# A change to a kernel

A Trainium2 kernel in raw Bass for eight cores. Each change is traced through the code before it is run; then its result is given, and at the end why.

## The inputs

From the reference program:

~~~python
kernel_name = 'mk_recurrent_d1_jaxref_1024_c9a68d'
def setup_inputs(seed: int = 0):
    np.random.seed(seed)
    _w = jnp.asarray
    def _L0_attn_setup():
        import jax, jax.numpy as jnp
        import numpy as np
        B, L, E, H, G, W, D = (2, 4096, 1024, 16, 2, 256, 64)
        def _rope(q, k, sin, cos):
            qe, qo = (q[..., ::2], q[..., 1::2])
            ke, ko = (k[..., ::2], k[..., 1::2])
            q_rot = jnp.concatenate([qe * cos - qo * sin, qe * sin + qo * cos], axis=-1)
            k_rot = jnp.concatenate([ke * cos - ko * sin, ke * sin + ko * cos], axis=-1)
            return (q_rot, k_rot)
        key = jax.random.key(seed)
        ks = jax.random.split(key, 8)
        kv_dim = E // (H // G)
        s = 0.02
        return {'x': jax.random.normal(ks[0], (B, L, E), jnp.float32), 'Wq1': jax.random.normal(ks[1], (E, E), jnp.float32) * s, 'Wq2': jax.random.normal(ks[2], (E, E), jnp.float32) * s, 'Wk1': jax.random.normal(ks[3], (E, kv_dim), jnp.float32) * s, 'Wk2': jax.random.normal(ks[4], (E, kv_dim), jnp.float32) * s, 'Wv': jax.random.normal(ks[5], (E, kv_dim), jnp.float32) * s, 'Wout': jax.random.normal(ks[6], (E, E), jnp.float32) * s, 'bout': jnp.zeros((E,), jnp.float32), 'lq1': jnp.full((D,), 0.1, jnp.float32), 'lk1': jnp.full((D,), 0.1, jnp.float32), 'lq2': jnp.full((D,), -0.1, jnp.float32), 'lk2': jnp.full((D,), -0.1, jnp.float32)}
    _L0_attn_in = _L0_attn_setup()
    def _L0_ffn_setup():
        import jax, jax.numpy as jnp
        import numpy as np
        DIM = 1024
        HIDDEN = 3072
        SCALE = 1.0 / 127.0
        def _dequant(w_int, dtype):
            return w_int.astype(dtype) * jnp.asarray(SCALE, dtype)
        key = jax.random.key(seed)
        k_x, k_g, k_u, k_d = jax.random.split(key, 4)
        x = jax.random.normal(k_x, (4, 2048, DIM), dtype=jnp.float32)
        w_gate = jax.random.randint(k_g, (HIDDEN, DIM), -127, 128, dtype=jnp.int32)
        w_up = jax.random.randint(k_u, (HIDDEN, DIM), -127, 128, dtype=jnp.int32)
        w_down = jax.random.randint(k_d, (DIM, HIDDEN), -127, 128, dtype=jnp.int32)
        return {'x': x, 'w_gate': w_gate, 'w_up': w_up, 'w_down': w_down}
    _L0_ffn_in = _L0_ffn_setup()
    _d = {
        "L0_attn_x": _L0_attn_in["x"],
        "L0_attn_Wq1": _L0_attn_in["Wq1"],
        "L0_attn_Wq2": _L0_attn_in["Wq2"],
        "L0_attn_Wk1": _L0_attn_in["Wk1"],
        "L0_attn_Wk2": _L0_attn_in["Wk2"],
        "L0_attn_Wv": _L0_attn_in["Wv"],
        "L0_attn_Wout": _L0_attn_in["Wout"],
        "L0_attn_bout": _L0_attn_in["bout"],
        "L0_attn_lq1": _L0_attn_in["lq1"],
        "L0_attn_lk1": _L0_attn_in["lk1"],
        "L0_attn_lq2": _L0_attn_in["lq2"],
        "L0_attn_lk2": _L0_attn_in["lk2"],
        "L0_ffn_w_gate": _L0_ffn_in["w_gate"],
        "L0_ffn_w_up": _L0_ffn_in["w_up"],
        "L0_ffn_w_down": _L0_ffn_in["w_down"],
    }
    _x0 = _d["L0_attn_x"]
    _d["L0_attn_x"] = jax.random.normal(jax.random.fold_in(jax.random.key(seed), 1), (2, 16384, 1024), dtype=_x0.dtype)
    del _x0
    return _d
~~~

## The kernel

This version passes the check below. Parts that the changes do not touch are left out, as marked.

~~~python
import numpy as np
from contextlib import ExitStack
import concourse.bass as bass
import concourse.mybir as mybir
from concourse.bass_utils import run_bass_kernel_spmd
F32 = mybir.dt.float32
BF16 = mybir.dt.bfloat16
I32 = mybir.dt.int32
AF = mybir.ActivationFunctionType
ALU = mybir.AluOpType
AX = mybir.AxisListType
B, L, E, H, G, W, D = 2, 16384, 1024, 16, 2, 256, 64
HID = 3072
NCORE = 8
QPC = 4096
NW = 16
AW = 2176
ACH = AW // 128
HT = 512
NH = QPC // HT
NGRP = NH // 2
EPS = 1e-5
INV127 = 1.0 / 127.0
C_GATE = 0.5 * INV127
C_DOWN = 0.25 * INV127 ** 3
TB = [(0, 512), (512, 512), (1024, 512), (1536, 512), (2048, 128)]
NTB = len(TB)
NCK = ACH + 8
NPS = 8
PAIRS = [(0, p) for p in range(5)] + [(1, p) for p in range(5)]
PAIRS += [(tb, p) for p in range(5, 9) for tb in (0, 1)]
PAIRS += [(tb, p) for tb in (2, 4, 3) for p in range(9)]
NPP = len(PAIRS)
assert NPP % 2 == 1
IDX = {pair: pp for pp, pair in enumerate(PAIRS)}
ORDER = [*range(12), 16, 17, 18, 19, 12, 13, 14, 15, 20, 21, 22, 23, 24]
SLOT = dict(zip(range(4, NCK), [1, 3, 4, 4, 8, 9, 10, 11, 13, 14, 15, 16, 19, 21, 23, 25, 26, 36, 38, 40, 42]))
NEED = [max(ORDER.index(c) for c in range(t0 // 128, (t0 + tn) // 128)) + 1 for t0, tn in TB]
WQ_AT = {1: 3, 4: 4, 6: 5, 8: 6, 10: 7}
VALUES_AT = {16: 0, 18: 1, 26: 2, 35: 4, 44: 3}
VALUE_ORDER = list(VALUES_AT.values())
EVICT_V_AFTER = {14: 0, 15: 1, 19: 2, 20: 4}
STORE_Q_AT = {10: (0, 0), 11: (1, 0), 18: (0, 1), 19: (1, 1), 24: (2, 0), 28: (2, 1), 33: (4, 0), 37: (4, 1), 42: (3, 0)}
CAST_WD_AT = {7: 0, 12: 1, 17: 2, 22: 3, 27: 4, 31: 5, 35: 6}
NWB = 3
NWD = 3
def by_step(f, items):
    at = {}
    for i in items:
        at.setdefault(f(i), []).append(i)
    return at
XT_AT = by_step(lambda i: SLOT[i], range(4, NCK))
STATS_AT = by_step(lambda i: i - 5 if i < 8 else SLOT[i] - 4, range(5, NCK))
SHIFT_AT = by_step(lambda i: i - 4 if i < 8 else SLOT[i] - 3, range(5, NCK))
LOADX_AT = by_step(lambda i: max(SLOT[i - 4] - 1, 0), range(8, NCK))
NM = 48
ND = 16
SPG = NM + ND
NST = SPG * NGRP
NU = 256
NJ = 8 * NH
NEND = NST + 3
NA = 3
NG = 6
NX = 4
NPT = 44
UNITS = []
for _s in range(NST):
    _u = sum(map(len, UNITS))
    UNITS.append(list(range(_u, min(_u + (2 if NM <= _s < SPG else 1), NU))))
assert sum(map(len, UNITS)) == NU
STEP_OF = {u: s for s, us in enumerate(UNITS) for u in us}
def _core_tables(qq):
    inv = np.exp(np.arange(0, D, 2, dtype=np.float64) * (-np.log(10000.0) / D))
    pos = (2048 * qq + np.arange(AW, dtype=np.float64))[None, :]
    ang = np.tile(inv, 4)[:, None] * pos
    return np.cos(ang).astype(np.float32), np.sin(ang).astype(np.float32)
def is_m(s):
    return s < NST and s % SPG < NM
def m_index(s):
    return (s // SPG) * NM + s % SPG
def d_index(s):
    return (s // SPG) * ND + s % SPG - NM
def m_step(i):
    return (i // NM) * SPG + i % NM
def d_step(dd):
    return (dd // ND) * SPG + NM + dd % ND
def recip_step(v):
    return STEP_OF[2 * v + 1] + 1
def combine_step(u):
    r = recip_step(u // 2)
    return r + 2 if u % 2 and not NM <= r + 1 <= SPG + 1 else r + 1
def value_step(qd):
    return combine_step(4 * qd + 3) + 2
RECIP_AT = by_step(recip_step, range(NU // 2))
COMBINE_AT = by_step(combine_step, range(NU))
VALUE_AT = {value_step(qd): qd for qd in range(NU // 4)}
OUT_STEP = []
for _j in range(NJ):
    OUT_STEP.append(max(d_step(_j), value_step(8 * (_j // 8) + 7) + 1, OUT_STEP[-1] + 1 if _j else 0))
OUT_AT = {s: j for j, s in enumerate(OUT_STEP)}
assert len(VALUE_AT) == NU // 4 and max(OUT_STEP) < NST
EARLY_AT = {4 + 5 * c: c for c in range(8)}
XN_AT = {NM + c: c for c in range(8)}
LATE_AT = {SPG * g + 45 + 2 * c: 8 * g + c for g in range(1, NGRP - 1) for c in range(8)}
XLOAD_AT = {**EARLY_AT, **LATE_AT}
STAT_AT = {**{s + 3: c for s, c in EARLY_AT.items()}, **{s + 1: c for s, c in LATE_AT.items()}}
NORM_AT = {**{s + 4: c for s, c in EARLY_AT.items()}, **{s + 2: c for s, c in LATE_AT.items()}}
TURN_AT = by_step(combine_step, range(NPT))
SHARED = []
for _s in range(NEND):
    SHARED += [("tr", u) for u in TURN_AT.get(_s, [])]
    SHARED += [("op", OUT_AT[_s])] if _s in OUT_AT else []
    SHARED += [("av", VALUE_AT[_s])] if _s in VALUE_AT else []
DOWN_TILE = [ct if half % 2 == 0 else 7 - ct for half in range(NH) for ct in range(8)]
LOADS = []
BUF_OF = []
# ... lines 118 to 120 left out
for _d, _ct in enumerate(DOWN_TILE):
    if _ct in _held:
        _b = _held.index(_ct)
    else:
        _b = _last.index(min(_last)) if None not in _held else _held.index(None)
        LOADS.append((_d, _b, _last[_b]))
        _held[_b] = _ct
# ... lines 128 to 130 left out
LOAD_AT = {}
for _d, _b, _free in LOADS:
    LOAD_AT.setdefault(d_step(_free) + 1 if _free >= 0 else 24 + 6 * _b, []).append((_d, _b, _free))
TURN = {use: n for n, use in enumerate(SHARED)}
Q_AT = {STEP_OF[16 * (b - 2) + 8] + 2: b for b in range(2, ACH)}
def build_nc():
    nc = bass.Bass("TRN2", target_bir_lowering=False)
    ap = lambda name, shape, dt, kind: nc.dram_tensor(name, shape, dt, kind=kind).ap()
# ... lines 139 to 157 left out
    with ExitStack() as ctx:
        sb = lambda n, s, d: ctx.enter_context(nc.sbuf_tensor(n, s, d))
        mksem = lambda n: ctx.enter_context(nc.semaphore(n))
        ident_sb = sb("ident_sb", [128, 128], BF16)
        zbias = sb("zbias", [128, 1], F32)
        epsb = sb("epsb", [128, 1], F32)
        mhalf = sb("mhalf", [128, 1], F32)
        bcol = sb("bcol", [128, 8], F32)
        lamt = sb("lamt", [128, 8], F32)
# ... lines 167 to 181 left out
        def cast_wd(e, ct):
            e.dma_start(out=scr_wd[ct * 128:(ct + 1) * 128, :],
                        in_=wd_i[ct * 128:(ct + 1) * 128, :]).then_inc(s_pd[ct], 16)
        def load_q(e, b):
            for part in range(2):
                e.wait_ge(s_qs[min(b // 4, NTB - 1)][part], 16 * 2)
            for hh in range(2):
                for half in range(2):
                    r0 = hh * 64 + half * 32
                    e.dma_start(out=q_sb[b % 2][r0:r0 + 32].rearrange("p i b s t -> p i (b s t)"),
                                in_=scr_q[b, half].rearrange("(i h r) x -> h r i x", i=2, h=2)[hh]
                                ).then_inc(s_qb[b % 2], 16)
        s_lv = mksem("s_lv")
        s_lm = mksem("s_lm")
        s_lr = mksem("s_lr")
        s_lb = mksem("s_lb")
        s_le = mksem("s_le")
        s_lc = mksem("s_lc")
        s_bo = mksem("s_bo")
        s_xa = [mksem(f"s_xa{i}") for i in range(4)]
        s_tab = [mksem(f"s_tab{i}") for i in range(NTB)]
        s_wk = mksem("s_wk")
        s_wks = mksem("s_wks")
        s_wq = [mksem(f"s_wq{i}") for i in range(NPS)]
        s_wv = mksem("s_wv")
        s_ast = mksem("s_ast")
        s_amv = mksem("s_amv")
        s_ave = mksem("s_ave")
        s_ars = mksem("s_ars")
        s_abi = mksem("s_abi")
        s_axe = mksem("s_axe")
        s_axt = mksem("s_axt")
        s_axv = mksem("s_axv")
        s_pj = mksem("s_pj")
        s_r1 = mksem("s_r1")
        s_r2 = mksem("s_r2")
        s_q1 = mksem("s_q1")
        s_q2 = mksem("s_q2")
        s_pv = mksem("s_pv")
        s_vv = mksem("s_vv")
        with ExitStack() as c1:
            sb1 = lambda n, s, d: c1.enter_context(nc.sbuf_tensor(n, s, d))
            ps1 = lambda n, s, d: c1.enter_context(nc.psum_tensor(n, s, d))
            rst = [[sb1(f"rst{i}{h}", [128, 4, NPS, 128], BF16) for h in range(2)] for i in range(2)]
            rst += [rst[0], rst[1], [sb1(f"rst4{h}", [128, 1, NPS, 128], BF16) for h in range(2)]]
            kst = [sb1(f"kst{h}", [128, AW], BF16) for h in range(2)]
            ones1 = sb1("ones1", [1, 128], F32)
            wk_sb = sb1("wk_sb", [128, 8, 256], BF16)
            wv_sb = sb1("wv_sb", [128, 8, 128], BF16)
            wq_sb = sb1("wq_sb", [128, NPS, 8, 256], BF16)
            cos_sb = [sb1(f"cos_sb{i}", [128, TB[i][1]], F32) for i in range(NTB)]
            sin_sb = [sb1(f"sin_sb{i}", [128, TB[i][1]], F32) for i in range(NTB)]
            xa_f32 = [sb1(f"xa_f32_{i}", [128, E], F32) for i in range(4)]
            xa_tm = [sb1(f"xa_tm{i}", [128, E], BF16) for i in range(2)]
            xna_fm = [sb1(f"xna_fm{i}", [128, 8, 512], BF16) for i in range(3)]
            xna_fm += [xna_fm[0], sb1("xna_fm4", [128, 8, 128], BF16)]
            rt = [sb1(f"rt{i}", [128, 512], F32) for i in range(4)]
            bnb = sb1("bnb", [128, 2, 12], F32)
            mvb = sb1("mvb", [128, NCK, 2], F32)
            ve = sb1("ve", [128, NCK], F32)
            rstd = sb1("rstd", [128, NCK], F32)
            abias = sb1("abias", [128, NCK], F32)
            lv_sb = sb1("lv_sb", [1, 256], F32)
            dots = sb1("dots", [1, 130], F32)
            bo_sb = sb1("bo_sb", [128, 8], F32)
            ps_e, ps_o, ps_x = [None] * 2, [None] * 2, [None] * 2
            ps_e[1] = ps1("ps_e1", [128, 512], F32)
            ps_x[1] = ps1("ps_x1", [128, 8, 128], BF16)
            ps_e[0] = ps1("ps_e0", [128, 512], F32)
            ps_o[1] = ps1("ps_o1", [128, 512], F32)
            ps_x[0] = ps1("ps_x0", [128, 8, 128], BF16)
            ps_o[0] = ps1("ps_o0", [128, 512], F32)
            ps_v = ps1("ps_v", [128, 512], F32)
            ps_lam = ps1("ps_lam", [128, 2], F32)
            def chunk_src(i):
                c = ORDER[i]
                if c < ACH:
                    return x_attn[c * 128:(c + 1) * 128, :]
                return x_ffn[(c - ACH) * 128:(c - ACH + 1) * 128, :]
            def chunk_dst(i):
                c = ORDER[i]
                j = c % 4 if c < ACH else c - ACH
                buf = xna_fm[c // 4] if c < ACH else xn_fm
                return buf[:, :, j * 128:j * 128 + 128]
            def project_gpsimd(e):
                e.dma_start(out=ident_sb[:], in_=iden).then_inc(s_iden, 16)
                def load_wq(t):
                    e.dma_start(out=wq_sb[:, t].rearrange("p k n -> p (k n)"),
                                in_=wq_f[t * 128:(t + 1) * 128, :]).then_inc(s_wq[t], 16)
                def rsqrt(i):
                    e.wait_ge(s_amv, i + 1)
                    e.tensor_tensor(ve[:, i:i + 1], mvb[:, i, 1:2], epsb[:], ALU.add).then_inc(s_ave, 1)
                    e.wait_ge(s_ave, i + 1)
                    e.tensor_tensor(rstd[:, i:i + 1], ve[:, i:i + 1], mhalf[:],
                                    ALU.pow).then_inc(s_ars, 1)
                e.wait_ge(s_const, 1)
                rsqrt(0)
                e.dma_start(out=wk_sb[:].rearrange("p k n -> p (k n)"), in_=wk_f).then_inc(s_wk, 16)
                rsqrt(1)
                rsqrt(2)
                load_wq(0)
                rsqrt(3)
                load_wq(1)
                rsqrt(4)
                load_wq(2)
                for pp in range(NPP):
                    tb, p = PAIRS[pp]
                    t0, tn = TB[tb]
                    if pp in WQ_AT:
                        load_wq(WQ_AT[pp])
                    if pp == 5:
                        e.dma_start(out=wv_sb[:].rearrange("p k n -> p (k n)"), in_=wv_f).then_inc(s_wv, 16)
                    if pp == 9:
                        e.wait_ge(s_bo, 16)
                        e.tensor_scalar(bcol[:], bo_sb[:], C_DOWN, None, ALU.mult).then_inc(s_bc, 1)
                    if pp in CAST_WD_AT:
                        cast_wd(e, CAST_WD_AT[pp])
                    if pp in (39, 41, 43):
                        m = (pp - 39) // 2
                        e.dma_start(out=wgut[m][:].rearrange("p k n -> p (k n)"),
                                    in_=wgu_i[m * 128:(m + 1) * 128, :]).then_inc(s_cv[m], 16)
                    if p == 0:
                        d1, d2 = kst[0][:, t0:t0 + tn], kst[1][:, t0:t0 + tn]
                        cut = lambda a: a[:, 0:tn]
                    else:
                        d1 = rst[tb][0][:, 0:tn // 128, p - 1, :]
                        d2 = rst[tb][1][:, 0:tn // 128, p - 1, :]
                        cut = lambda a: a[:, 0:tn].rearrange("p (j t) -> p j t", t=128)
                        if tb in (2, 3) and p % 4 == 1:
                            e.wait_ge(s_qs[tb - 2][p // 4], 16 * 2)
                    e.wait_ge(s_r1, pp + 1)
                    e.tensor_tensor(d1, cut(rt[0]), cut(rt[1]), ALU.subtract).then_inc(s_q1, 1)
                    e.wait_ge(s_r2, pp + 1)
                    e.tensor_tensor(d2, cut(rt[2]), cut(rt[3]), ALU.add).then_inc(s_q2, 1)
                    for i in STATS_AT.get(pp, []):
                        rsqrt(i)
            def project_sync(e):
                def load_x(i):
                    if i >= 4:
                        e.wait_ge(s_axe, i - 3)
                    e.dma_start(out=xa_f32[i % 4][:], in_=chunk_src(i)).then_inc(s_xa[i % 4], 16)
                def load_tab(tb):
                    t0, tn = TB[tb]
                    e.dma_start(out=cos_sb[tb][:], in_=tcos[:, t0:t0 + tn]).then_inc(s_tab[tb], 16)
                    e.dma_start(out=sin_sb[tb][:], in_=tsin[:, t0:t0 + tn]).then_inc(s_tab[tb], 16)
                def store_q(tb, part):
                    b0, n = TB[tb][0] // 128, TB[tb][1] // 128
                    e.wait_ge(s_q1, IDX[tb, 4 * part + 4] + 1)
                    e.wait_ge(s_q2, IDX[tb, 4 * part + 4] + 1)
                    for half in range(2):
                        e.dma_start(out=scr_q[b0:b0 + n, half].rearrange("j r (a t) -> r j a t", t=128)
                                    [:, :, 4 * part:4 * part + 4],
                                    in_=rst[tb][half][:, 0:n, 4 * part:4 * part + 4, :]).then_inc(s_qs[tb][part], 16)
                def copy_k(part, t0, t1, last):
                    e.wait_ge(s_q1, last + 1)
                    e.wait_ge(s_q2, last + 1)
                    for half in range(2):
                        for i in range(4):
                            br, g = divmod(i, 2)
                            r0 = g * 64 + half * 32
                            e.dma_start(out=k_sb[br][r0:r0 + 32, t0:t1],
                                        in_=kst[half][32 * i:32 * i + 32, t0:t1]).then_inc(s_kc[part], 16)
                for i in range(4):
                    load_x(i)
                load_tab(0)
                for i in range(4, 8):
                    load_x(i)
                load_tab(1)
                e.dma_start(out=bo_sb[:], in_=bout).then_inc(s_bo, 16)
                e.dma_start(out=lv_sb[:], in_=lvec).then_inc(s_lv, 16)
                for pp in range(NPP):
                    for i in LOADX_AT.get(pp, []):
                        load_x(i)
                    if pp in (9, 11, 22):
                        load_tab({9: 2, 11: 4, 22: 3}[pp])
                    if pp in STORE_Q_AT:
                        store_q(*STORE_Q_AT[pp])
                    if pp == 21:
                        copy_k(0, 0, 1536, IDX[2, 0])
                    if pp == 23:
                        for b in range(2):
                            load_q(e, b)
                    if pp == 39:
                        copy_k(1, 1536, AW, IDX[3, 0])
                for i in range(2):
                    e.wait_ge(s_kc[i], 16 * 8)
                    for tb in (2, 4):
                        e.wait_ge(s_qs[tb][i], 16 * 2)
                store_q(3, 1)
            def project_tensor(e):
                def transposes(i):
                    e.wait_ge(s_axe, i + 1)
                    if i >= 2:
                        e.wait_ge(s_axv, i - 1)
                    for k in range(8):
                        ins = e.transpose(ps_x[i % 2][:, k, :], xa_tm[i % 2][:, k * 128:(k + 1) * 128],
                                          ident_sb[:])
                        if k == 7:
                            ins.then_inc(s_axt, 1)
                def pair(pp):
# ... lines 382 to 392 left out
                    for half, ps in ((0, ps_e), (1, ps_o)):
                        for k in range(8):
                            w = wk_sb[:, k, half * 128:half * 128 + 128] if p == 0 else \
                                wq_sb[:, p - 1, k, half * 128:half * 128 + 128]
                            ins = e.matmul(ps[pp % 2][:, 0:tn], w, xna_fm[tb][:, k, 0:tn],
# ... lines 398 to 400 left out
                def values(tb):
                    vi = VALUE_ORDER.index(tb)
                    if vi == 0:
                        e.wait_ge(s_wv, 16)
                    else:
                        e.wait_ge(s_vv, vi)
                    nj = TB[tb][1] // 128
                    for j in range(nj):
                        for k in range(8):
                            ins = e.matmul(ps_v[:, j * 128:(j + 1) * 128],
                                           xna_fm[tb][:, k, j * 128:(j + 1) * 128], wv_sb[:, k, :],
                                           start=(k == 0), stop=(k == 7))
                            if j == nj - 1 and k == 7:
                                ins.then_inc(s_pv, 1)
# ... lines 415 to 417 left out
                for pp in range(NPP):
                    pair(pp)
                    for i in XT_AT.get(pp, []):
                        transposes(i)
                    if pp in VALUES_AT:
                        values(VALUES_AT[pp])
                    if pp == 16:
                        e.wait_ge(s_lr, 1)
                        e.matmul(ps_lam[:], ones1[:], dots[:, 128:130],
                                 start=True, stop=True).then_inc(s_lb, 1)
            def project_vector(e):
                def stats(i):
                    buf = xa_f32[i % 4]
                    e.wait_ge(s_xa[i % 4], 16 * (i // 4 + 1))
                    e.bn_stats(bnb[:, i % 2, 0:6], buf[:, 0:512])
                    e.bn_stats(bnb[:, i % 2, 6:12], buf[:, 512:1024]).then_inc(s_ast, 1)
                    e.wait_ge(s_ast, i + 1)
                    e.bn_aggr(mvb[:, i, :], bnb[:, i % 2, :]).then_inc(s_amv, 1)
                def shift(i):
                    e.wait_ge(s_ars, i + 1)
                    e.scalar_tensor_tensor(abias[:, i:i + 1], mvb[:, i, 0:1], -1.0, rstd[:, i:i + 1],
                                           ALU.mult, ALU.mult).then_inc(s_abi, 1)
                def rope(pp):
                    tb, p = PAIRS[pp]
# ... lines 442 to 448 left out
                    pe, po = ps_e[pp % 2][:, 0:tn], ps_o[pp % 2][:, 0:tn]
                    e.tensor_tensor(rt[0][:, 0:tn], pe, cs, ALU.mult)
                    e.tensor_tensor(rt[1][:, 0:tn], po, sn, ALU.mult).then_inc(s_r1, 1)
                    if pp >= 1:
                        e.wait_ge(s_q2, pp)
                    e.tensor_tensor(rt[2][:, 0:tn], pe, sn, ALU.mult)
                    e.tensor_tensor(rt[3][:, 0:tn], po, cs, ALU.mult).then_inc(s_r2, 1)
                e.memset(zbias[:], 0.0)
                e.memset(epsb[:], EPS)
                e.memset(mhalf[:], -0.5)
                e.memset(lamc[:], 1.0)
                e.memset(ones1[:], 1.0).then_inc(s_const, 1)
                def evict_x(i):
                    e.wait_ge(s_axt, i + 1)
                    e.tensor_copy(chunk_dst(i), ps_x[i % 2][:]).then_inc(s_axv, 1)
# ... lines 464 to 471 left out
                e.wait_ge(s_wk, 16)
                e.tensor_scalar(wk_sb[:], wk_sb[:], 0.125, None, ALU.mult).then_inc(s_wks, 1)
                evict_x(3)
                stats(4)
                shift(4)
                for pp in range(NPP):
                    rope(pp)
                    for i in SHIFT_AT.get(pp, []):
                        shift(i)
                    for i in STATS_AT.get(pp, []):
                        stats(i)
                    if pp == 7:
                        e.wait_ge(s_lv, 16)
                        e.tensor_tensor(dots[:, 0:64], lv_sb[:, 0:64], lv_sb[:, 64:128], ALU.mult)
                        e.tensor_tensor(dots[:, 64:128], lv_sb[:, 128:192], lv_sb[:, 192:256],
                                        ALU.mult).then_inc(s_lm, 1)
                        e.wait_ge(s_lm, 1)
                        e.tensor_reduce(dots[:, 128:129], dots[:, 0:64], AX.X, ALU.add)
                        e.tensor_reduce(dots[:, 129:130], dots[:, 64:128], AX.X, ALU.add).then_inc(s_lr, 1)
                    if pp == 22:
                        e.wait_ge(s_le, 1)
                        e.tensor_tensor(lamt[:, 4:5], lamt[:, 2:3], lamt[:, 3:4],
                                        ALU.subtract).then_inc(s_lc, 1)
                        e.wait_ge(s_lc, 1)
                        e.tensor_scalar(lamt[:, 5:6], lamt[:, 4:5], 0.8, None, ALU.add).then_inc(s_lc, 1)
                        e.wait_ge(s_lc, 2)
                        e.tensor_scalar(lamt[:, 6:7], lamt[:, 5:6], 0.1, 0.9,
                                        ALU.max, ALU.min).then_inc(s_lc, 1)
                        e.wait_ge(s_lc, 3)
                        for i in range(4):
                            ins = e.tensor_scalar(lamc[:, 2 * i + 1:2 * i + 2], lamt[:, 6:7], -1.0, None,
                                                  ALU.mult)
                            if i == 3:
                                ins.then_inc(s_lamc, 1)
            def project_scalar(e):
                def normalise(i):
                    e.wait_ge(s_xa[i % 4], 16 * (i // 4 + 1))
                    e.wait_ge(s_abi, i + 1)
                    if i >= 2:
                        e.wait_ge(s_axt, i - 1)
                    e.activation(xa_tm[i % 2][:], xa_f32[i % 4][:], AF.Identity,
                                 bias=abias[:, i:i + 1], scale=rstd[:, i:i + 1]).then_inc(s_axe, 1)
                def evict_x(i):
                    e.wait_ge(s_axt, i + 1)
                    e.activation(chunk_dst(i), ps_x[i % 2][:], AF.Identity,
                                 bias=zbias[:], scale=1.0).then_inc(s_axv, 1)
                def evict_v(tb):
                    b0, n = TB[tb][0] // 128, TB[tb][1] // 128
                    e.wait_ge(s_pv, VALUE_ORDER.index(tb) + 1)
                    e.activation(v_tm[:, b0:b0 + n, :].rearrange("p j d -> p (j d)"),
                                 ps_v[:, 0:n * 128], AF.Identity, bias=zbias[:], scale=1.0).then_inc(s_vv, 1)
                e.wait_ge(s_const, 1)
                for i in range(NCK + 1):
                    if i < NCK:
                        normalise(i)
                    if i - 1 >= 4 and i != 8:
                        evict_x(i - 1)
                    if i == 7:
                        evict_x(7)
                    if i - 1 in EVICT_V_AFTER:
                        evict_v(EVICT_V_AFTER[i - 1])
                    if i - 1 == 14:
                        e.wait_ge(s_lb, 1)
                        e.activation(lamt[:, 2:4], ps_lam[:], AF.Exp,
                                     bias=zbias[:], scale=1.0).then_inc(s_le, 1)
                evict_v(3)
        s_w = [mksem(f"s_w{i}") for i in range(NWB)]
        s_cs = [mksem(f"s_cs{i}") for i in range(NWB)]
        s_wd = [mksem(f"s_wd{i}") for i in range(NWD)]
        s_wo = mksem("s_wo")
        s_x = mksem("s_x")
        s_xw = [mksem(f"s_xw{i}") for i in range(NX)]
        s_out = [mksem(f"s_out{i}") for i in range(NX)]
        s_st = mksem("s_st")
        s_mv = mksem("s_mv")
        s_ve = mksem("s_ve")
        s_rd = mksem("s_rd")
        s_bi = mksem("s_bi")
# ... lines 550 to 573 left out
        with ExitStack() as c2:
            sb2 = lambda n, s, d: c2.enter_context(nc.sbuf_tensor(n, s, d))
            ps2 = lambda n, s, d: c2.enter_context(nc.psum_tensor(n, s, d))
# ... lines 577 to 601 left out
            def gate_use(i):
                return (i // NM) * (2 * NM + ND) + 2 * (i % NM)
            def down_use(dd):
                return (dd // ND) * (2 * NM + ND) + 2 * NM + dd % ND
            def tile_rows(t, j):
                r0 = (j // 8 * 8 + DOWN_TILE[j]) * 128
                return t[r0:r0 + 128, :]
            def half_of(ap3, hf):
                return ap3[:, hf * HT:(hf + 1) * HT]
            def main_gpsimd(e):
                def cast_tile(w):
                    e.wait_ge(s_up, 2 * (w - NWB) + 2)
                    e.wait_ge(s_cs[w % NWB], 16 * ((w - NWB) // NWB + 1))
                    e.dma_start(out=wgut[w % NWB][:].rearrange("p k n -> p (k n)"),
                                in_=wgu_i[w * 128:(w + 1) * 128, :]).then_inc(s_cv[w], 16)
                def rsqrt(c):
                    e.wait_ge(s_mv, c + 1)
                    e.tensor_tensor(ve2[:], mvb2[:, 1:2], epsb[:], ALU.add).then_inc(s_ve, 1)
                    e.wait_ge(s_ve, c + 1)
                    if c >= 1:
                        e.wait_ge(s_xe, c)
                    e.tensor_tensor(rstd2[:], ve2[:], mhalf[:], ALU.pow).then_inc(s_rd, 1)
                def signs(v):
                    e.wait_ge(s_rz, v + 1)
                    if v == 0:
                        e.wait_ge(s_lamc, 1)
                    e.tensor_tensor(rl[:, v % 4, :], rz[:, v % 4, :], lamc[:], ALU.mult).then_inc(s_rl, 1)
                def scale(u):
                    e.wait_ge(s_rl, u // 2 + 1)
                    i = 4 * (u % 2)
                    p4 = p_sb[u % 4][:].rearrange("p h b k -> p (h b) k")
                    e.tensor_tensor(p4, p4, rl[:, (u // 2) % 4, i:i + 4].unsqueeze(2).to_broadcast([128, 4, 256]),
                                    ALU.mult).then_inc(s_sc, 1)
                def add_x(j):
                    e.wait_ge(s_pr, j + 1)
                    e.wait_ge(s_xw[j % NX], 16 * (j // NX + 1))
                    e.tensor_tensor(xw[j % NX][:], xw[j % NX][:], g_sb[j % NG][:], ALU.add).then_inc(s_os, 1)
                e.wait_ge(s_vv, NTB)
                for s in range(NEND):
# ... lines 641 to 647 left out
                    if s in (11, 17, 23, 29):
                        k = (s - 11) // 3
                        e.dma_start(out=wout_sb[:, k:k + 2, :],
                                    in_=wout[128 * k:128 * k + 256, :].rearrange("(k p) n -> p k n", p=128)
                                    ).then_inc(s_wo, 16)
                    for v in RECIP_AT.get(s, []):
                        signs(v)
                        scale(2 * v)
# ... lines 656 to 661 left out
                def store_tile(w):
                    e.wait_ge(s_cv[w], 16)
                    e.dma_start(out=scr_gu[w * 128:(w + 1) * 128, :],
                                in_=wgut[w % NWB][:].rearrange("p k n -> p (k n)")).then_inc(s_cs[w % NWB], 16)
                def load_tile(w):
                    m = w % 24
                    e.wait_ge(s_up, 2 * (w - NWB) + 2)
                    if w < 24 + NWB:
                        e.wait_ge(s_cs[w % NWB], 16 * (24 // NWB))
                    e.dma_start(out=wgut[w % NWB][:].rearrange("p k n -> p (k n)"),
                                in_=scr_gu[m * 128:(m + 1) * 128, :]).then_inc(s_w[w % NWB], 16)
                def load_down(dd, b, free):
                    ct = DOWN_TILE[dd]
                    if dd < 8:
                        e.wait_ge(s_pd[ct], 16)
                    if free >= 0:
                        e.wait_ge(s_ga, d_step(free) + 1)
                    e.dma_start(out=wd_sb[b][:].rearrange("p k n -> p (k n)"),
                                in_=scr_wd[ct * 128:(ct + 1) * 128, :]).then_inc(s_wd[b], 16)
                def load_xw(j):
                    if j >= NX:
                        e.wait_ge(s_out[j % NX], 16 * (j // NX))
                    e.dma_start(out=xw[j % NX][:], in_=tile_rows(x_res, j)).then_inc(s_xw[j % NX], 16)
                def transpose_d(u):
                    qd, c = divmod(u, 4)
                    e.wait_ge(s_A, u + 1)
                    if c == 0:
                        e.wait_ge(s_av, qd - 1)
                    e.dma_start_transpose(out=dT_sb[qd % 2][:, c],
                                          in_=d_sb[c][:].rearrange("p h k -> p (h k)")).then_inc(s_dt[c], 16)
                def store_xn(c):
                    e.wait_ge(s_xe, c + 1)
                    e.dma_start(out=scr_xn[c * 128:(c + 1) * 128, :], in_=xn_tm[:]).then_inc(s_xs, 16)
                def transpose_x(c, rows):
                    if c % 8 == 0:
                        e.wait_ge(s_up, NM * (c // 8 + 1))
                    e.dma_start_transpose(out=xn_fm[:, :, (c % 8) * 128:(c % 8 + 1) * 128],
                                          in_=rows).then_inc(s_xv, 16)
                def store(j):
                    if j == NJ - 1:
                        e.wait_ge(s_ol, 1)
                    else:
                        e.wait_ge(s_os, j + 1)
                    e.dma_start(out=tile_rows(out, j), in_=xw[j % NX][:]).then_inc(s_out[j % NX], 16)
# ... lines 706 to 747 left out
            def main_tensor(e):
                def scores(u):
# ... lines 750 to 752 left out
                    if u == 0:
                        e.wait_ge(s_r2, NPP - 1)
                        e.wait_ge(s_axv, NCK)
                    if u == 1:
                        e.wait_ge(s_r2, NPP)
# ... lines 758 to 772 left out
                def bank_free(use):
                    w = use - 3
                    if w < 0:
                        return
                    grp, r = divmod(w, 2 * NM + ND)
                    if r >= 2 * NM:
                        e.wait_ge(s_u, d_step(grp * ND + r - 2 * NM) + 1)
                    elif r % 2 == 0:
                        e.wait_ge(s_u, m_step(grp * NM + r // 2) + 1)
                    else:
                        e.wait_ge(s_h, grp * NM + r // 2 + 1)
# ... lines 784 to 798 left out
                def up(i):
                    w, hf = divmod(i, 2)
                    bank_free(gate_use(i) + 1)
                    for k in range(8):
                        ins = e.matmul(ps_f[(gate_use(i) + 1) % 3][:], wgut[w % NWB][:, 8 + k, :],
                                       half_of(xn_fm[:, k, :], hf), start=(k == 0), stop=(k == 7))
                        if k == 7:
                            ins.then_inc(s_up, 1)
# ... lines 807 to 825 left out
                def shared_free(use):
                    n = TURN[use]
                    if n == 0:
                        e.wait_ge(s_vv, NTB)
                    if n == 1:
                        e.wait_ge(s_le, 1)
                    if n >= 2:
                        kind, idx = SHARED[n - 2]
                        e.wait_ge({"av": s_ae, "op": s_pr, "tr": s_te}[kind], idx + 1)
                def transpose_u(u):
                    shared_free(("tr", u))
                    ps = ps_m[TURN["tr", u] % 2][:].bitcast(BF16)
                    e.wait_ge(s_A, u + 1)
                    for b in range(4):
                        ins = e.transpose(ps[:, 128 * b:128 * b + 128],
                                          d_sb[u % 4][:, b // 2, (b % 2) * 128:(b % 2) * 128 + 128], ident_sb[:])
                        if b == 3:
                            ins.then_inc(s_tp, 1)
                def values(qd):
                    shared_free(("av", qd))
                    ps = ps_m[TURN["av", qd] % 2]
                    n = qd // 4
                    if 4 * qd < NPT:
                        e.wait_ge(s_te, 4 * qd + 4)
                    else:
                        for c in range(4):
                            e.wait_ge(s_dt[c], 16 * (qd + 1 - NPT // 4))
                    for kb in range(2):
                        for g in range(2):
                            ins = e.matmul(ps[64 * g:64 * g + 64, :].rearrange("p (c t) -> p c t", t=128),
                                           v_tm[:, n + kb, 64 * g:64 * g + 64],
                                           dT_sb[qd % 2][:, :, 2 * g + kb, :],
                                           start=(kb == 0), stop=(kb == 1))
                            if kb == 1 and g == 1:
                                ins.then_inc(s_av, 1)
                def project_out(j):
                    hh, ct = j // 8, DOWN_TILE[j]
                    shared_free(("op", j))
                    e.wait_ge(s_ae, 8 * hh + 8)
                    if j == 0:
                        e.wait_ge(s_wo, 16 * 4)
                    for k in range(8):
                        ins = e.matmul(ps_m[TURN["op", j] % 2][:], wout_sb[:, k, ct * 128:(ct + 1) * 128],
                                       a_sb[hh % NA][:, k, :], start=(k == 0), stop=(k == 7))
                        if k == 7:
                            ins.then_inc(s_ow, 1)
# ... lines 872 to 891 left out
            def main_vector(e):
                def maxima(u):
                    e.wait_ge(s_s, u + 1)
                    for h in range(2):
                        e.tensor_reduce(negm[:, u % 4, 2 * h:2 * h + 2], ps_s[(2 * u + h) % 3][:],
                                        AX.X, ALU.max, negate=True).then_inc(s_mx, 1)
                def recips(v):
                    e.wait_ge(s_p, 4 * v + 4)
                    if v >= 4:
                        e.wait_ge(s_rl, v - 3)
                    e.reciprocal(rz[:, v % 4, :], zs[:, v % 4, :]).then_inc(s_rz, 1)
                def combine(u):
                    e.wait_ge(s_sc, u + 1)
                    if 4 <= u < NPT + 4:
                        e.wait_ge(s_tp, u - 3)
                    elif u >= 4:
                        e.wait_ge(s_dt[u % 4], 16 * ((u - NPT) // 4))
                    e.tensor_tensor(d_sb[u % 4][:], p_sb[u % 4][:, :, 0, :], p_sb[u % 4][:, :, 1, :],
                                    ALU.add).then_inc(s_A, 1)
                def gate_out(j):
                    e.wait_ge(s_ow, j + 1)
                    e.wait_ge(s_u, d_step(j) + 1)
                    if j == 0:
                        e.wait_ge(s_bc, 1)
                    g = g_sb[j % NG][:]
                    e.scalar_tensor_tensor(g, ps_m[TURN["op", j] % 2][:], bcol[:, DOWN_TILE[j]:DOWN_TILE[j] + 1], g,
                                           ALU.add, ALU.mult).then_inc(s_pr, 1)
                def add_last(j):
                    e.wait_ge(s_pr, j + 1)
                    e.wait_ge(s_xw[j % NX], 16 * (j // NX + 1))
                    e.tensor_tensor(xw[j % NX][:], xw[j % NX][:], g_sb[j % NG][:], ALU.add).then_inc(s_ol, 1)
                def gate_in(s):
                    e.wait_ge(s_th, s + 1)
                    if is_m(s):
# ... lines 926 to 928 left out
                        e.scalar_tensor_tensor(u_sb[i % 2][:], tnh[s % 2][:], 1.0, ps_f[gate_use(i) % 3][:],
                                               ALU.add, ALU.mult).then_inc(s_u, 1)
                    else:
                        dd = d_index(s)
                        if dd >= NG:
                            e.wait_ge(s_os, dd - NG + 1)
                        e.scalar_tensor_tensor(g_sb[dd % NG][:], tnh[s % 2][:], 1.0,
                                               ps_f[down_use(dd) % 3][:], ALU.add, ALU.mult).then_inc(s_u, 1)
                def hidden(i):
                    e.wait_ge(s_up, i + 1)
                    e.wait_ge(s_u, m_step(i) + 1)
                    e.tensor_tensor(half_of(h_sb[:, i % NM // 2, :], i % 2), ps_f[(gate_use(i) + 1) % 3][:],
                                    u_sb[i % 2][:], ALU.mult).then_inc(s_h, 1)
                e.wait_ge(s_q2, NPP)
                e.wait_ge(s_vv, NTB)
                for s in range(NEND):
# ... lines 945 to 954 left out
                    if s in NORM_AT:
                        c = NORM_AT[s]
                        e.wait_ge(s_rd, c + 1)
                        e.scalar_tensor_tensor(abias2[:], mvb2[:, 0:1], -1.0, rstd2[:],
                                               ALU.mult, ALU.mult).then_inc(s_bi, 1)
                    if s - 1 in LATE_AT:
                        e.wait_ge(s_x, 16 * (LATE_AT[s - 1] + 1))
# ... lines 962 to 982 left out
            def main_scalar(e):
                def exps(u, h):
                    e.wait_ge(s_mx, 2 * u + h + 1)
                    if h == 0 and u >= 4:
                        e.wait_ge(s_A, u - 3)
                    for p in range(2):
                        i = 2 * h + p
                        zi = 4 * (u % 2) + i
                        ins = e.activation(p_sb[u % 4][:, h, p, :], ps_s[(2 * u + h) % 3][:, p, :], AF.Exp,
                                           bias=negm[:, u % 4, i:i + 1], scale=1.0,
                                           accum_out=zs[:, (u // 2) % 4, zi:zi + 1])
                        if p == 1:
                            ins.then_inc(s_p, 1)
                def evict_a(qd):
                    t, ch = divmod(qd, 2)
                    hh, tt = divmod(t, 4)
                    e.wait_ge(s_av, qd + 1)
                    if hh >= NA:
                        e.wait_ge(s_ow, 8 * (hh - NA) + 8)
                    e.activation(a_sb[hh % NA][:, 4 * ch:4 * ch + 4, tt * 128:(tt + 1) * 128],
                                 ps_m[TURN["av", qd] % 2][:].rearrange("p (c t) -> p c t", t=128),
                                 AF.Identity, bias=zbias[:], scale=C_DOWN).then_inc(s_ae, 1)
                def evict_t(u):
                    qd, c = divmod(u, 4)
                    e.wait_ge(s_tp, u + 1)
                    if qd >= 2:
                        e.wait_ge(s_av, qd - 1)
                    e.activation(dT_sb[qd % 2][:, c].rearrange("p b t -> p (b t)"),
                                 ps_m[TURN["tr", u] % 2][:].bitcast(BF16)[:, 0:512], AF.Identity,
                                 bias=zbias[:], scale=1.0).then_inc(s_te, 1)
                def normalise(c):
                    e.wait_ge(s_bi, c + 1)
                    if 1 <= c <= 8:
                        e.wait_ge(s_xs, 16 * c)
                    elif c > 8:
                        e.wait_ge(s_xv, 16 * c)
                    e.activation(xn_tm[:], xc[:], AF.Identity,
                                 bias=abias2[:], scale=rstd2[:]).then_inc(s_xe, 1)
                def tanh(s):
                    e.wait_ge(s_ga, s + 1)
                    if s >= 2:
                        e.wait_ge(s_u, s - 1)
                    use = gate_use(m_index(s)) if is_m(s) else down_use(d_index(s))
                    e.activation(tnh[s % 2][:], ps_f[use % 3][:], AF.Tanh, bias=zbias[:],
                                 scale=C_GATE if is_m(s) else C_DOWN).then_inc(s_th, 1)
                e.wait_ge(s_q2, NPP)
                for s in range(NST):
# ... lines 1030 to 1046 left out
                def _(e):
                    project_gpsimd(e)
                    main_gpsimd(e)
                @blk.sync
                def _(e):
                    project_sync(e)
                    main_sync(e)
                @blk.tensor
                def _(e):
                    project_tensor(e)
                    main_tensor(e)
                @blk.vector
                def _(e):
                    project_vector(e)
                    main_vector(e)
                @blk.scalar
                def _(e):
                    project_scalar(e)
                    main_scalar(e)
    return nc
_BUILD_CACHE = {}
def _get_nc():
    if "nc" not in _BUILD_CACHE:
        _BUILD_CACHE["nc"] = build_nc()
    return _BUILD_CACHE["nc"]
def _k_major(w, cols):
    return np.ascontiguousarray(w[:, cols].reshape(8, 128, len(cols)).transpose(1, 0, 2).reshape(128, -1))
# ... lines 1074 to 1086 left out
    for core in range(NCORE):
# ... lines 1088 to 1114 left out
    for core in range(NCORE):
# ... lines 1116 to 1120 left out
~~~

## The check

Each version is built for the chip and then run in the instruction-level simulator with its race detector on. The run must end, and the outputs must be finite and agree with the reference within bounds. A version can fail by a data race, a semaphore race, a deadlock, NaN or inf, wrong values, a read of memory that it has not written, or a refusal by the build. The simulator fills memory that was never written with NaN and refuses most reads of bytes that still belong to an earlier tile. The race detector takes semaphore waits and drains, with what follows from them, as order. Queue order serves between TensorE's matmuls and transposes, except in the row-tile case below; on another engine it does not order a compute instruction's write after an earlier compute instruction's read, whatever the distance. It also counts as data races, when nothing orders them, two engines on one PSUM bank and 32-partition quadrant, reads included; two matmuls from different row tiles of one tiling mode into one bank and quadrant; and two Pool instructions in which different Q7 cores both read or both write the same 16 partitions, the cores being counted from each operand's start partition. A wait on an engine's compute instruction covers its earlier compute instructions. Most reads of SBUF or PSUM bytes last written under another tensor's name are refused, padding included.

## Change 1, to the kernel above

~~~diff
--- before.py
+++ after.py
@@ -34,12 +34,12 @@
 assert NPP % 2 == 1
 IDX = {pair: pp for pp, pair in enumerate(PAIRS)}
 ORDER = [*range(12), 16, 17, 18, 19, 12, 13, 14, 15, 20, 21, 22, 23, 24]
-SLOT = dict(zip(range(4, NCK), [1, 3, 4, 4, 8, 9, 10, 11, 13, 14, 15, 16, 19, 21, 23, 25, 26, 36, 38, 40, 42]))
+SLOT = dict(zip(range(4, NCK), [1, 3, 4, 4, 8, 10, 12, 14, 15, 16, 18, 19, 20, 22, 23, 25, 26, 36, 38, 40, 42]))
 NEED = [max(ORDER.index(c) for c in range(t0 // 128, (t0 + tn) // 128)) + 1 for t0, tn in TB]
 WQ_AT = {1: 3, 4: 4, 6: 5, 8: 6, 10: 7}
-VALUES_AT = {16: 0, 18: 1, 26: 2, 35: 4, 44: 3}
+VALUES_AT = {16: 0, 20: 1, 26: 2, 35: 4, 44: 3}
 VALUE_ORDER = list(VALUES_AT.values())
-EVICT_V_AFTER = {14: 0, 15: 1, 19: 2, 20: 4}
+EVICT_V_AFTER = {14: 0, 16: 1, 19: 2, 20: 4}
 STORE_Q_AT = {10: (0, 0), 11: (1, 0), 18: (0, 1), 19: (1, 1), 24: (2, 0), 28: (2, 1), 33: (4, 0), 37: (4, 1), 42: (3, 0)}
 CAST_WD_AT = {7: 0, 12: 1, 17: 2, 22: 3, 27: 4, 31: 5, 35: 6}
 NWB = 3
@@ -50,8 +50,9 @@
         at.setdefault(f(i), []).append(i)
     return at
 XT_AT = by_step(lambda i: SLOT[i], range(4, NCK))
-STATS_AT = by_step(lambda i: i - 5 if i < 8 else SLOT[i] - 4, range(5, NCK))
-SHIFT_AT = by_step(lambda i: i - 4 if i < 8 else SLOT[i] - 3, range(5, NCK))
+STATS_AT = by_step(lambda i: i - 5, range(5, 8))
+SHIFT_AT = by_step(lambda i: i - 4, range(5, 8))
+SCALE_AT = by_step(lambda i: SLOT[i - 3] + 1, range(8, NCK))
 LOADX_AT = by_step(lambda i: max(SLOT[i - 4] - 1, 0), range(8, NCK))
 NM = 48
 ND = 16
@@ -209,6 +210,9 @@
         s_ave = mksem("s_ave")
         s_ars = mksem("s_ars")
         s_abi = mksem("s_abi")
+        s_am = mksem("s_am")
+        s_aq = mksem("s_aq")
+        s_ab2 = mksem("s_ab2")
         s_axe = mksem("s_axe")
         s_axt = mksem("s_axt")
         s_axv = mksem("s_axv")
@@ -241,6 +245,9 @@
             ve = sb1("ve", [128, NCK], F32)
             rstd = sb1("rstd", [128, NCK], F32)
             abias = sb1("abias", [128, NCK], F32)
+            amean = sb1("amean", [128, NCK], F32)
+            asq = sb1("asq", [128, NCK], F32)
+            junk = sb1("junk", [128, E], BF16)
             lv_sb = sb1("lv_sb", [1, 256], F32)
             dots = sb1("dots", [1, 130], F32)
             bo_sb = sb1("bo_sb", [128, 8], F32)
@@ -274,6 +281,14 @@
                     e.wait_ge(s_ave, i + 1)
                     e.tensor_tensor(rstd[:, i:i + 1], ve[:, i:i + 1], mhalf[:],
                                     ALU.pow).then_inc(s_ars, 1)
+                def scale_shift(i):
+                    e.wait_ge(s_aq, i - 7)
+                    e.tensor_scalar(ve[:, i:i + 1], asq[:, i:i + 1], 1.0 / E, EPS, ALU.mult, ALU.add).then_inc(s_ave, 1)
+                    e.wait_ge(s_ave, i + 1)
+                    e.tensor_tensor(rstd[:, i:i + 1], ve[:, i:i + 1], mhalf[:], ALU.pow).then_inc(s_ars, 1)
+                    e.wait_ge(s_ars, i + 1)
+                    e.tensor_tensor(abias[:, i:i + 1], amean[:, i:i + 1], rstd[:, i:i + 1],
+                                    ALU.mult).then_inc(s_ab2, 1)
                 e.wait_ge(s_const, 1)
                 rsqrt(0)
                 e.dma_start(out=wk_sb[:].rearrange("p k n -> p (k n)"), in_=wk_f).then_inc(s_wk, 16)
@@ -315,6 +330,8 @@
                     e.tensor_tensor(d2, cut(rt[2]), cut(rt[3]), ALU.add).then_inc(s_q2, 1)
                     for i in STATS_AT.get(pp, []):
                         rsqrt(i)
+                    for i in SCALE_AT.get(pp, []):
+                        scale_shift(i)
             def project_sync(e):
                 def load_x(i):
                     if i >= 4:
@@ -506,7 +523,10 @@
             def project_scalar(e):
                 def normalise(i):
                     e.wait_ge(s_xa[i % 4], 16 * (i // 4 + 1))
-                    e.wait_ge(s_abi, i + 1)
+                    if i < 8:
+                        e.wait_ge(s_abi, i + 1)
+                    else:
+                        e.wait_ge(s_ab2, i - 7)
                     if i >= 2:
                         e.wait_ge(s_axt, i - 1)
                     e.activation(xa_tm[i % 2][:], xa_f32[i % 4][:], AF.Identity,
@@ -520,6 +540,15 @@
                     e.wait_ge(s_pv, VALUE_ORDER.index(tb) + 1)
                     e.activation(v_tm[:, b0:b0 + n, :].rearrange("p j d -> p (j d)"),
                                  ps_v[:, 0:n * 128], AF.Identity, bias=zbias[:], scale=1.0).then_inc(s_vv, 1)
+                def measure(i):
+                    e.wait_ge(s_xa[i % 4], 16 * (i // 4 + 1))
+                    if i > 8:
+                        e.wait_ge(s_aq, i - 8)
+                    e.activation(junk[:], xa_f32[i % 4][:], AF.Identity, bias=zbias[:], scale=-1.0 / E,
+                                 accum_out=amean[:, i:i + 1]).then_inc(s_am, 1)
+                    e.wait_ge(s_am, i - 7)
+                    e.activation(junk[:], xa_f32[i % 4][:], AF.Square, bias=amean[:, i:i + 1], scale=1.0,
+                                 accum_out=asq[:, i:i + 1]).then_inc(s_aq, 1)
                 e.wait_ge(s_const, 1)
                 for i in range(NCK + 1):
                     if i < NCK:
@@ -528,6 +557,8 @@
                         evict_x(i - 1)
                     if i == 7:
                         evict_x(7)
+                    if 8 <= i + 2 < NCK:
+                        measure(i + 2)
                     if i - 1 in EVICT_V_AFTER:
                         evict_v(EVICT_V_AFTER[i - 1])
                     if i - 1 == 14:
~~~

### Trace

1. Hunks in order.
- SLOT: chunks 9..17 move to 10,12,14,15,16,18,19,20,22; this shifts XT_AT and LOADX_AT.
- VALUES_AT: values(1) moves 18→20. EVICT_V_AFTER: evict_v(1) follows chunk 16.
- STATS_AT and SHIFT_AT cover only chunks 5..7. New SCALE_AT: chunk i at SLOT[i-3]+1.
- New semaphores s_am, s_aq, s_ab2.
- New SBUF tensors amean, asq ([128,25] F32) and junk ([128,1024] BF16).
- GpSimd scale_shift: reads asq, amean; writes ve, rstd, abias; s_ave, s_ars, s_ab2.
- normalise(i≥8) waits on s_ab2.
- ScalarE measure: reads xa_f32, writes junk, amean, asq; called as measure(i+2).

2. Tables. NCK = 25, NPP = 45. PAIRS: 0-4 (0,0..4), 5-9 (1,0..4), 10-17 alternate tb 0/1 for p=5..8, 18-26 tb 2, 27-35 tb 4, 36-44 tb 3.
SLOT: 4:1, 5:3, 6:4, 7:4, 8:8, 9:10, 10:12, 11:14, 12:15, 13:16, 14:18, 15:19, 16:20, 17:22, 18:23, 19:25, 20:26, 21:36, 22:38, 23:40, 24:42.
SCALE_AT (chunk:step): 8:4, 9:5, 10:5, 11:9, 12:11, 13:13, 14:15, 15:16, 16:17, 17:19, 18:20, 19:21, 20:23, 21:24, 22:26, 23:27, 24:37.
LOADX (chunk:step): 8:0, 9:2, 10:3, 11:3, 12:7, 13:9, 14:11, 15:13, 16:14, 17:15, 18:17, 19:18, 20:19, 21:21, 22:22, 23:24, 24:25.
NEED = 4, 8, 12, 20, 13 for tb 0..4. Position 16 is chunk 12, positions 17-19 are chunks 13-15, all tb 3, whose buffer is xna_fm[0].

3. ScalarE order. Trip i runs normalise(i), evict_x(i-1), measure(i+2). Trip 6: N6, E5, M8. Trip 7: N7, E6, E7, M9. Trip 8: N8, M10. Trip 9: N9, E8, M11. Trip 22 holds M24, the last.

4. Cycle among the early chunks? M8 needs load_x(8), which waits s_axe ≥ 5 (N4), already issued. M(i+2) needs the load waiting on N(i-2), earlier in the same queue. N7 follows M8 and needs shift(7) at step 3 of VectorE; T6 and T7 run at pp 4. E6, E7 precede M9, so pair 5 gets s_axv ≥ 8. scale_shift(8) at Pool step 4 waits s_aq ≥ 1 (M8), independent of pair 5. At Pool step 5, scale_shift(9) needs M9 and scale_shift(10) needs M10, which follows N8. N8 needs s_ab2 ≥ 1 (step 4) and s_axt ≥ 7 (T6, pp 4). The chain resolves by pp 5.

5. General rule. scale_shift(c) at Pool step SLOT[c-3]+1 needs M(c) in trip c-2, behind N(c-2) and E(c-3). E(c-3) needs T(c-3) at pp SLOT[c-3], one step earlier. T(c-3) needs only N(c-3) and E(c-5). N(c-2) needs scale_shift(c-2), at an earlier Pool step. T(c) at SLOT[c] needs N(c), so Pool step SLOT[c-3]+1, which needs pair SLOT[c-3]+1 ≤ SLOT[c]; pair(pp) is issued before the transposes of pp. Every row satisfies this: chunk 13 has 13 ≤ 16, chunk 24 has 37 ≤ 42.

6. Does a pair wait for an eviction stuck behind a measure? Pair 18 needs E11 (trip 12): behind N12 (Pool step 11), T11 at 14, M13 whose load sits at sync step 9. Pair 27 needs E12, trip 13. Pair 36 needs E19 in trip 20: N20 needs Pool step 23, T19 is at 25, M21 needs the load at sync step 21. The waits inside pair and rope are left out.

7. Sync queue. load_x(13) at step 9 waits N9 (Pool step 5). Step 10 store_q(0,0) waits s_q ≥ 5; step 11 loads chunk 14 (N10), then store_q(1,0) waits s_q ≥ 10; Pool step 9's scale_shift(11) comes after those increments. Step 18: load 19 waits N15 (Pool 16), then store_q(0,1) waits s_q ≥ 17. Step 19: load 20, then s_q ≥ 18. Pool needs M20 only at step 23. Step 21: load 21 waits N17 (Pool 19); copy_k waits s_q ≥ 19. Step 22: load 22 waits N18 (Pool 20, T16 at 20). Step 24: load 23 waits N19, then store_q(2,0) waits s_q ≥ 23. Step 25: load 24 waits N20. Pool waits on s_qs[0][0] at pp 19, s_qs[0][1] at 23, s_qs[1][*] at 37 and 41; the stores sit at sync steps 10, 18, 11, 19 and depend on earlier Pool steps only.

8. evict_v placement. Trip 15 ends with evict_v(0), needing values(0) at pp 16, and the Exp needing s_lb at pp 16; E14 (T14 at 18) precedes them. Trip 17: N17, E16 (T16 at 20), M19, evict_v(1). values(1) at pp 20 follows T16, and waits s_vv ≥ 1 from trip 15. T16 needs N16, trip 16, after evict_v(0). values(2) at 26 waits s_vv ≥ 2, trip 17. Trip 20: E19, M22, evict_v(2) waits pp 26; M22 serves Pool step 26 and precedes it. Trip 21: N21 (Pool 24), E20, M23, evict_v(4) waits pp 35; M23 serves Pool 27 and comes first. M24 follows T21 at 36, Pool 37. No cycle.

9. xna_fm[0] reuse. E16 writes xna_fm[3] = xna_fm[0], columns 0:128; its last readers are pair 16 and values(0) at pp 16. E16 waits s_axt ≥ 17, T16 at pp 20, later on TensorE, which covers them. rst reuse is unchanged. xna_fm[1] has no alias, so values(1) at 20 is free.

10. Counts. s_ave and s_ars reach 8 after rsqrt(7) at Pool step 2; scale_shift(8) brings 9 = i+1. Only Pool increments them, in chunk order. s_aq: M(i) gives i-7; s_am likewise; s_ab2 gives i-7 for N(i). s_abi now ends at 8, matching `i < 8`.

11. Races on the new buffers. junk: the Square waits `s_am ≥ i-7` on the Identity before it, and the next Identity waits `s_aq ≥ i-8` on the previous Square, so each overwrite is ordered. amean as bias is read after that s_am wait; the Trainium skill's "VectorE: DVE Perf Modes" warns that a ScalarE accumulator output reads stale in the next op without a semaphore, and here one stands. Pool reads asq and amean after `s_aq ≥ i-7`, which covers the earlier Identity. ve, rstd, abias are chained by s_ave, s_ars, s_ab2, each column written once. mhalf was already behind s_const. Reload of xa_f32[i%4] waits s_axe ≥ i+1, from N(i), issued after M(i) on ScalarE, so M's reads are covered.

12. Two Pool instructions on the same partitions: all operands start at partition 0, so the same Q7 core handles each group of 16. The ve write is not touching rst or rt, its neighbours' operands.

13. PSUM. Banks in allocation order are separate tensors; E16 on ps_x[0] and T18 are ordered by `s_axv ≥ i-1`; evict_v against values by s_pv and s_vv. Nothing new lands on a bank.

14. Arithmetic. amean = Σ(-x/E) = -mean. Square of (x - mean) sums to E·var; ve = var + EPS; abias = -mean·rstd, same as before. The Trainium skill's "ScalarE activation tables" page says the accumulator adds the fp32 results, so the BF16 junk does not round them. Whether accum_out starts from zero: each column is a fresh destination, and the unchanged exps use the same form on reused zs columns, where a carried sum would corrupt the softmax; a read of the unwritten column is not indicated by any printed operand.

15. Legality and space. tensor_scalar with two immediates on SBUF F32 is allowed on GpSimd, no PSUM operand. Growth is about 2.3 KiB per partition; the total cannot be formed, as several allocations are left out.

16. Weighing. No deadlock, count mismatch or unordered access appears in the printed lines. The riskiest new access is the amean bias read right after its accumulation, closed by `e.wait_ge(s_am, i - 7)`. Remaining doubt lies in SBUF room and the unseen waits in pair. The forecast is a pass.

Verdict before the run: it passes the check (chance of passing: 77 in 100).

### Result

The version passed the check. It also gave the right result on a Trainium2 chip.

## Why change 1 passed

A near version failed with a data race:

~~~text
RaceCondition: Single-core race (core 0)
WRITE(junk) without proper synchronization with prior op WRITE(junk) which is Activation instruction #16, but this WRITE is only synchronized with Activation instructions through #15.
Prior Instruction I-16172 : ACT Activation out=[dt.bfloat16@junk_set:[[1024, 128], [1, 1024]], dt.float32@asq_set+9:[[25, 128], [1, 1]]] in=[dt.float32@xa_f32_1_set:[[1024, 128], [1, 1024]], dt.float32@amean_set+9:[[25, 128], [1, 1]], 1, 0] func=ActivationFunctionType.Square  update:S[s_aq]++1
[cut]
~~~

From that version to this one:

~~~diff
--- before.py
+++ after.py
@@ -543,4 +543,6 @@
                 def measure(i):
                     e.wait_ge(s_xa[i % 4], 16 * (i // 4 + 1))
+                    if i > 8:
+                        e.wait_ge(s_aq, i - 8)
                     e.activation(junk[:], xa_f32[i % 4][:], AF.Identity, bias=zbias[:], scale=-1.0 / E,
                                  accum_out=amean[:, i:i + 1]).then_inc(s_am, 1)
~~~

The easiest place to break was `junk`, which both activations of every `measure` overwrite. The rule comes from the message and the check: to the race detector, ScalarE queue order does not order two writes to the same bytes; a semaphore wait or a drain does. `e.wait_ge(s_am, i - 7)` orders each Square after its Identity, and `e.wait_ge(s_aq, i - 8)` orders each Identity after the previous Square.

The near version lacked the second wait. I-16172 is the Square of `measure(9)`: it writes `asq_set+9` and reads `xa_f32_1`. Counting ScalarE activations (normalise 0 to 7, evict_x 4 to 7, two for `measure(8)`, two for `measure(9)`) makes it #16, and #15 is the Identity that the `s_am` wait covers. The racing write is likely the Identity of `measure(10)`. Only `normalise(8)` lies between them, and its waits (`s_ab2` ≥ 1, `s_axt` ≥ 7) reach back to earlier instructions.

`measure(9)` escaped because `evict_x(7)` waits for transposes(7), which waits for `normalise(7)`, issued after `measure(8)`. With the added line, `measure(10)` waits for `s_aq` ≥ 2, the increment of I-16172.

No instruction reads `junk`, so harm on the chip is doubtful; the near version on the chip was not run.

The trace in hindsight. Step 11 decided it: it named both waits on `junk`, including `s_aq ≥ i-8`, the line the near version lacked.

Step 16 ranked the `amean` bias read as riskiest, while the near run broke on the `junk` overwrite.

Steps 4 to 6 rested partly on left-out waits in `pair` and `rope`. Step 10's `s_abi` total rested on left-out shift calls, and step 14 inferred the accumulator's zero start. The pass settles SBUF room and deadlock; the chip result settles the accumulator start for these inputs.

To carry over. When a change adds ScalarE activations kept only for `accum_out` and they share one throwaway output tile, check that a semaphore wait that covers the previous writer, or a drain, orders each write to that tile after it, across calls as well as within one.
